# A change to a kernel

A Trainium2 kernel in raw Bass for eight cores. Each change is traced through the code before it is run; then its result is given, and at the end why.

## The inputs

From the reference program:

~~~python
kernel_name = 'mk_seq_preln_d1_jaxref_1024_51de8e'
def setup_inputs(seed: int = 0):
    np.random.seed(seed)
    _w = jnp.asarray
    def _L0_attn_setup():
        import jax, jax.numpy as jnp
        import numpy as np
        B, T, D = (1, 2048, 1024)
        H = 16
        HD = D // H
        WINDOW = 128
        NEG = -10000000000.0
        def _mask(t):
            i = jnp.arange(t)[:, None]
            j = jnp.arange(t)[None, :]
            return ((j <= i) & (j >= i - WINDOW)).astype(jnp.float32)
        def _genetic_fitness(g):
            t = g.shape[2]
            dot = jnp.einsum('bhid,bhjd->bhij', g, g)
            nrm = jnp.linalg.norm(g, axis=-1)
            corr = dot / (nrm[..., :, None] * nrm[..., None, :] + 1e-08)
            corr = jnp.nan_to_num(corr, nan=0.0, posinf=1.0, neginf=-1.0)
            m = _mask(t)[None, None]
            corr = corr * m
            corr = (corr + 1.0) / 2.0
            gene_means = jnp.mean(corr, axis=3)
            denom = gene_means + 0.5
            sum_inv = jnp.sum(1.0 / denom, axis=2, keepdims=True)
            gene_fitness = 1.0 / (denom * sum_inv)
            weighted = corr * gene_fitness[..., None]
            masked = weighted * m + (1.0 - m) * NEG
            return jax.nn.softmax(masked, axis=-1)
        key = jax.random.key(seed)
        ks = jax.random.split(key, 7)
        s = 1.0 / np.sqrt(D)
        return {'x': jax.random.normal(ks[0], (B, T, D), jnp.float32), 'Wg': jax.random.normal(ks[1], (D, D), jnp.float32) * s, 'bg': jax.random.normal(ks[2], (D,), jnp.float32) * 0.01, 'Wv': jax.random.normal(ks[3], (D, D), jnp.float32) * s, 'bv': jax.random.normal(ks[4], (D,), jnp.float32) * 0.01, 'Wo': jax.random.normal(ks[5], (D, D), jnp.float32) * s, 'bo': jax.random.normal(ks[6], (D,), jnp.float32) * 0.01}
    _L0_attn_in = _L0_attn_setup()
    def _L0_ffn_setup():
        import jax, jax.numpy as jnp
        import numpy as np
        import math
        BETA = 0.9
        THRESHOLD = 1.0
        NUM_STEPS = 5
        ALPHA = 2.0
        @jax.custom_vjp
        def spike_fn(u):
            return (u > 0).astype(u.dtype)
        def _spike_fwd(u):
            return (spike_fn(u), u)
        def _spike_bwd(u, g):
            s = jnp.pi / 2.0 * ALPHA * u
            return (g * (ALPHA / 2.0) / (1.0 + s * s),)
        spike_fn.defvjp(_spike_fwd, _spike_bwd)
        key = jax.random.key(seed)
        k1, k2, k3 = jax.random.split(key, 3)
        n_embd = 1024
        x = jax.random.normal(k1, (4, 2048, n_embd), dtype=jnp.float32)
        W_fc = jax.random.normal(k2, (4 * n_embd, n_embd), dtype=jnp.float32) / math.sqrt(n_embd)
        W_proj = jax.random.normal(k3, (n_embd, 4 * n_embd), dtype=jnp.float32) / math.sqrt(4 * n_embd)
        return {'x': x, 'W_fc': W_fc, 'W_proj': W_proj}
    _L0_ffn_in = _L0_ffn_setup()
    _d = {
        "L0_attn_x": _L0_attn_in["x"],
        "L0_attn_Wg": _L0_attn_in["Wg"],
        "L0_attn_bg": _L0_attn_in["bg"],
        "L0_attn_Wv": _L0_attn_in["Wv"],
        "L0_attn_bv": _L0_attn_in["bv"],
        "L0_attn_Wo": _L0_attn_in["Wo"],
        "L0_attn_bo": _L0_attn_in["bo"],
        "L0_ffn_W_fc": _L0_ffn_in["W_fc"],
        "L0_ffn_W_proj": _L0_ffn_in["W_proj"],
    }
    _x0 = _d["L0_attn_x"]
    _d["L0_attn_x"] = jax.random.normal(jax.random.fold_in(jax.random.key(seed), 1), (8, 2048, 1024), dtype=_x0.dtype)
    del _x0
    return _d
~~~

## The kernel

This version passes the check below. Parts that the changes do not touch are left out, as marked.

~~~python
import contextlib
import numpy as np
import ml_dtypes
import concourse.bass as bass
import concourse.mybir as mybir
F32 = mybir.dt.float32
BF16 = mybir.dt.bfloat16
AF = mybir.ActivationFunctionType
ALU = mybir.AluOpType
AX = mybir.AxisListType.X
T, D, H, HD, FF = 2048, 1024, 16, 64, 4096
NT = T // 128
NC = D // 128
NF = FF // 128
BLK = 12288
NX = 7
ND = 32
BETA, THRESHOLD, NUM_STEPS = 0.9, 1.0, 5
CONST_VALS = [0.0, 1.0, 1e-8, 1e-5]
def spike_count(y):
    one, beta = np.float32(THRESHOLD), np.float32(BETA)
    mem, n = np.float32(0.0), 0
    for _ in range(NUM_STEPS):
        reset = np.float32(1.0) if mem - one > 0 else np.float32(0.0)
        mem = np.float32(np.float32(np.float32(beta * mem) + y) - reset * one)
        n += 1 if mem - one > 0 else 0
    return n
def spike_thresholds():
    found = []
    for k in range(1, NUM_STEPS + 1):
        lo, hi = 0, int(np.float32(4.0).view(np.int32))
        while hi - lo > 1:
            mid = (lo + hi) // 2
            if spike_count(np.int32(mid).view(np.float32)) >= k:
                hi = mid
            else:
                lo = mid
        found.append(float(np.int32(lo).view(np.float32)))
    return found
def build_core():
    nc = bass.Bass("TRN2", target_bir_lowering=False)
    xin = nc.dram_tensor("xin", [T, D], F32, kind="ExternalInput")
    wgT = nc.dram_tensor("wgT", [D, D], F32, kind="ExternalInput")
    wvT = nc.dram_tensor("wvT", [D, D], F32, kind="ExternalInput")
    woT = nc.dram_tensor("woT", [D, D], F32, kind="ExternalInput")
    wfcT = nc.dram_tensor("wfcT", [D, FF], F32, kind="ExternalInput")
    wprojT = nc.dram_tensor("wprojT", [FF, D], F32, kind="ExternalInput")
    bgo = nc.dram_tensor("bgo", [2, D], F32, kind="ExternalInput")
    bvp = nc.dram_tensor("bvp", [128, NC], F32, kind="ExternalInput")
    identb = nc.dram_tensor("identb", [128, 128], BF16, kind="ExternalInput")
    onesf = nc.dram_tensor("onesf", [128, 128], F32, kind="ExternalInput")
    onesb = nc.dram_tensor("onesb", [128, 64], BF16, kind="ExternalInput")
    w64 = nc.dram_tensor("w64", [128, 128], BF16, kind="ExternalInput")
    band = nc.dram_tensor("band", [128, 1024], BF16, kind="ExternalInput")
    constsI = nc.dram_tensor("constsI", [128, 4], F32, kind="ExternalInput")
    out = nc.dram_tensor("out", [T, D], F32, kind="ExternalOutput")
    x2d = nc.dram_tensor("x2d", [T, D], F32)
    xtd = nc.dram_tensor("xtd", [NT, 128, D], BF16)
    es = contextlib.ExitStack()
    def sem(name):
        return es.enter_context(nc.semaphore("sem_" + name))
    KB = 1024
    base = (nc.sbuf_base + 63) // 64 * 64
    def at(name, off, n, dt):
        return nc.alloc_sbuf_tensor_at(name, [128, n], dt, offset=base + off)
# ... lines 66 to 115 left out
    w += 4 * KB
    xnT = [at(f"xnT{i if i < 2 else i + 2}", w + 2 * KB * i, 1024, BF16) for i in range(5)]
    xnT = xnT[:2] + xnTc + xnT[2:]
    w += 10 * KB
# ... lines 120 to 139 left out
    x2.append(x2c)
    x2r = [at(f"x2r{i}", w + 4 * KB * i, 1024, F32) for i in range(2)]
    w += 8 * KB
    rec = at("rec", w + 2 * KB, 512, F32)
    x2n = at("x2n", w + 4 * KB, 1024, BF16)
    xt2 = [at(f"xt2{i}", w + 6 * KB * i, 1024, BF16) for i in range(2)]
    ob = [at(f"ob{i}", w + 2 * KB * i, 512, F32) for i in range(3)]
    cnt = [at(f"cnt{i}", w + 6 * KB + KB * i, 512, BF16) for i in range(2)]
    w += 8 * KB
    xT2a = at("xT2a", w, 4096, BF16)
    xT2 = [xT2a, xT2b]
    esb = contextlib.ExitStack()
    psT = [esb.enter_context(nc.psum_tensor(f"psT{i}", [128, 1024], BF16)) for i in range(2)]
    esb.close()
    ps = es.enter_context(nc.psum_tensor("ps", [128, 4096], F32))
    def bank(k, n=1):
        return ps[:, 512 * k:512 * (k + n)]
    SB = [6, 2]
    FB = [6, 7, 2, 3]
    YB = [4, 0]
# ... lines 160 to 179 left out
    s_is, s_sm, s_scl, s_cm, s_cv = sem("is"), sem("sm"), sem("scl"), sem("cm"), sem("cv")
    s_S, s_e, s_m = sem("S"), sem("e"), sem("m")
# ... lines 182 to 189 left out
    s_xT2 = {b: sem(f"xT2{b}") for b in range(1, 4)}
    s_F, s_r, s_h = sem("F"), sem("r"), sem("h")
    s_pj, s_y, s_c, s_o = sem("pj"), sem("y"), sem("c"), sem("o")
    s_x2r = [sem("x2r0"), sem("x2r1")]
    s_out = [sem(f"out{i}") for i in range(3)]
    for i, v in enumerate(CONST_VALS):
        nc.const_aps.register(F32, v, con_sb[:, i:i + 1])
    CST = [(onesb_sb, onesb), (bvp_sb, bvp), (w64_sb, w64)]
    N_CST = 16 * (1 + len(CST))
    TH = spike_thresholds()
    def gT(t, c, r0, n=1):
        a = BLK * (t // 4) + 512 * c + 128 * (t % 4)
        return R1[r0:r0 + 64, a:a + 128 * n]
    def g2T(t, c, r0, n=1):
        a = BLK * (t // 4) + 4096 + 512 * c + 128 * (t % 4)
        return R1[r0:r0 + 64, a:a + 128 * n]
    def turned(t, second):
        a = BLK * (t // 4) + (4096 if second else 0)
        return R1[:, a:a + 4096].rearrange("p (c q) -> p c q", c=NC)[
            :, :, 128 * (t % 4):128 * (t % 4) + 128]
    def vtile(t):
        a = BLK * (t // 4) + 8192 + 1024 * (t % 4)
        return R1[:, a:a + 1024]
    def by_head(tensor, off, row):
        return bass.AP(tensor, off, [[row, 128], [1, H], [0, HD]])
    def heads(ap):
        return ap.rearrange("p (h d) -> p h d", h=H)
    def wfc(k, f):
        src, kk = (wfcA, k) if k < 4 else (wfcB, k - 4)
        return src[:, 4096 * kk + 128 * f:4096 * kk + 128 * f + 128]
    def wproj(f, nh):
        for src, f0, f1 in ((wpA, 0, 8), (wpB, 8, 20), (wpC, 20, 28), (wpD, 28, 32)):
            if f0 <= f < f1:
                return src[:, 1024 * (f - f0) + 512 * nh:1024 * (f - f0) + 512 * nh + 512]
    def hid(f):
        return hA[:, 512 * f:512 * f + 512] if f < 24 else hB[:, 512 * (f - 24):512 * (f - 23)]
    def scores(u):
        ap = bank(SB[u % 2], 2).rearrange("p (a k) -> p a k", a=2)
        return ap[:, :, 128:512] if u < 8 else ap
    def shares(tensor, u):
        ap = tensor[:].rearrange("p (a k) -> p a k", a=2)
        return ap[:, :, 128:512] if u < 8 else ap
    def x_tile(t):
        return xe[t - 2] if 2 <= t < 6 else xa[t % 2]
    def wait_x(engine, t):
        if 2 <= t < 6:
            engine.wait_ge(s_xe[t - 2], 16)
        else:
            engine.wait_ge(s_x[t % 2], 16 * (t // 2 + 1 if t < 2 else t // 2 - 1))
    def gene_bank(t, nh):
        return (1, 4)[nh] if t == 1 else 2 + nh
    def gene_count(t, nh):
        return {(0, 0): 1, (1, 0): 2, (0, 1): 3}.get((t, nh), 2 * t + nh + 1)
    V_ORDER = [(v, 0) for v in range(4)] + [(v, 1) for v in range(4)] + \
        [(v, nh) for v in range(4, NT - 3) for nh in range(2)]
    V_BEHIND = [0, 0, 0, 2, 3, 2, 1, 2, 2, 1, 2, 2, 1, 2, 2, 2]
    V_UNTIL = [sum(V_BEHIND[:t + 1]) for t in range(NT)]
    def values_at(t):
        return range(V_UNTIL[t] - V_BEHIND[t], V_UNTIL[t])
    def v_done(v):
        return V_ORDER.index((v, 1)) + 1
    def value_bank(i):
        return 4 + i % 2
    def wait_turned(engine, t, second):
        if second:
            engine.wait_ge(s_tg2[t % 2], 16 * (t // 2 + 1))
        else:
            engine.wait_ge(s_tg[t % 3], 16 * (t // 3 + 1))
    X2_AT = [tt % 3 for tt in range(12)] + [0, 1, 0, 1]
    def x2_stores(tt):
        return 16 * X2_AT[:tt + 1].count(X2_AT[tt])
    NB = 2 * (NT - 1) + 9 + 1
    def o_chunk(d):
        return d - 5 if 0 <= d - 5 < 2 * NT else None
    def x2_chunk(d):
        return d - 6 if 0 <= d - 6 < 2 * NT else None
    def at_step(d, first):
        return (d - first) // 2 if d >= first and (d - first) % 2 == 0 and \
            (d - first) // 2 < NT else None
    def early_f(d):
        return [2 * (d - ND), 2 * (d - ND) + 1] if d >= ND else []
    N_EARLY = 2 * (NB - ND)
    def sync_program(sp):
        sp.dma_start(out=xa[0][:], in_=xin[0:128, :]).then_inc(s_x[0], 16)
        sp.dma_start(out=con_sb[:], in_=constsI[:]).then_inc(s_con, 16)
        sp.dma_start(out=ident_sb[:], in_=identb[:]).then_inc(s_id, 16)
        sp.dma_start(out=bgB[0:1, :], in_=bgo[0:1, :]).then_inc(s_bg, 16)
        sp.dma_start(out=onesf_sb[:], in_=onesf[:]).then_inc(s_bg, 16)
        sp.dma_start(out=xa[1][:], in_=xin[128:256, :]).then_inc(s_x[1], 16)
        sp.wait_ge(s_wg[0], 16)
        sp.dma_start(out=xe[0][:], in_=xin[256:384, :]).then_inc(s_xe[0], 16)
        sp.dma_start(out=band_sb[:, 0:256], in_=band[:, 0:256]).then_inc(s_bd, 16)
        sp.wait_ge(s_wg[1], 16)
        sp.dma_start(out=xe[1][:], in_=xin[384:512, :]).then_inc(s_xe[1], 16)
        def load_x(t):
            sp.wait_ge(s_xn, t - 1)
            sp.dma_start(out=x_tile(t)[:], in_=xin[128 * t:128 * (t + 1), :]
                         ).then_inc(s_xe[t - 2] if t < 6 else s_x[t % 2], 16)
        load_x(4)
        for t in range(2, NT + 2):
            if t < 5:
                load_x(t + 3)
            elif 5 < t < NT - 2:
                load_x(t + 2)
            if t == 6:
                sp.dma_start(out=band_sb[:, 256:1024], in_=band[:, 256:1024]).then_inc(s_cst, 16)
                for dst, src in CST:
                    sp.dma_start(out=dst[:], in_=src[:]).then_inc(s_cst, 16)
            if t == 8:
                sp.dma_start(out=bo_sb[:], in_=bass.AP(bgo, D, [[0, 128], [1, D]])
                             ).then_inc(s_bo, 16)
            if 2 <= t <= NT + 1:
                q = t - 2
                sp.wait_ge(s_gh, q + 1)
                sp.dma_start_transpose(out=turned(q, False), in_=ghat[q % 3][:]
                                       ).then_inc(s_tg[q % 3], 16)
            if t >= 3:
                q = t - 3
                sp.wait_ge(s_g2, q + 1)
                sp.dma_start_transpose(out=turned(q, True), in_=gh2[q % 2][:]
                                       ).then_inc(s_tg2[q % 2], 16)
        sp.wait_ge(s_g2, NT)
        sp.dma_start_transpose(out=turned(NT - 1, True), in_=gh2[(NT - 1) % 2][:]
                               ).then_inc(s_tg2[(NT - 1) % 2], 16)
        def load_xr(tt):
            if tt >= 2:
                sp.wait_ge(s_x2, 2 * tt - 2)
            sp.dma_start(out=xr[tt % 2][:], in_=xin[128 * tt:128 * (tt + 1), :]
                         ).then_inc(s_xr[tt % 2], 16)
        def load_xT2(b):
            for i in range(2):
                sp.wait_ge(s_xst[i], 16 * 2 * b)
            if b >= 2:
                sp.wait_ge(s_F, NF * (b - 1))
            sp.dma_start(out=xT2[b % 2][:].rearrange("p (t k) -> p t k", t=4),
                         in_=xtd[4 * b:4 * b + 4, :, :].rearrange("t p k -> p t k")
                         ).then_inc(s_xT2[b], 16)
        def load_x2r(tt):
            if tt >= 2:
                sp.wait_ge(s_o, 2 * tt - 2)
            sp.wait_ge(s_x2st[X2_AT[tt]], x2_stores(tt))
            sp.dma_start(out=x2r[tt % 2][:], in_=x2d[128 * tt:128 * (tt + 1), :]
                         ).then_inc(s_x2r[tt % 2], 16)
        def store_xt(tt):
            sp.wait_ge(s_xt2, tt + 1)
            sp.dma_start(out=xtd[tt, :, :], in_=xt2[tt % 2][:]).then_inc(s_xst[tt % 2], 16)
        sp.wait_ge(s_V, 2 * NT - 4)
        sp.wait_ge(s_inv, NT)
        for t in range(NT - 3, NT):
            wait_turned(sp, t, False)
        for t in range(NT - 2, NT):
            wait_turned(sp, t, True)
        load_xr(0)
        load_xr(1)
        for tt in range(NT):
            sp.wait_ge(s_x2, 2 * tt + 2)
            if tt + 2 < NT:
                load_xr(tt + 2)
            sp.dma_start(out=x2d[128 * tt:128 * (tt + 1), :], in_=x2[X2_AT[tt]][:]
                         ).then_inc(s_x2st[X2_AT[tt]], 16)
            if tt - 1 >= 4:
                store_xt(tt - 1)
        store_xt(NT - 1)
        load_xT2(1)
        sp.wait_ge(s_x2n, NT)
        for tt in range(11, NT):
            sp.wait_ge(s_x2st[X2_AT[tt]], x2_stores(tt))
        load_x2r(0)
        load_x2r(1)
        for tt in range(NT):
            if tt % 4 == 0 and tt // 4 + 2 < 4:
                load_xT2(tt // 4 + 2)
            for nh in range(2):
                n = 2 * tt + nh
                sp.wait_ge(s_o, n + 1)
                sp.dma_start(out=out[128 * tt:128 * (tt + 1), 512 * nh:512 * nh + 512],
                             in_=ob[n % 3][:]).then_inc(s_out[n % 3], 16)
            if tt + 2 < NT:
                load_x2r(tt + 2)
        for i in range(3):
            sp.wait_ge(s_out[i], 16 * len(range(i, 2 * NT, 3)))
    def gpsimd_program(gp):
        def load_cols(dst, src, nh, s):
            gp.dma_start(out=dst[:].rearrange("p (c d) -> p c d", c=NC)[:, :, 512 * nh:512 * nh + 512],
                         in_=src[:].rearrange("(c p) d -> p c d", p=128)[:, :, 512 * nh:512 * nh + 512]
                         ).then_inc(s, 16)
        for nh in range(2):
            load_cols(wg_sb, wgT, nh, s_wg[nh])
        gp.wait_ge(s_wg[1], 16)
        load_cols(wv_sb, wvT, 0, s_wv[0])
        gp.wait_ge(s_bd, 16)
        wait_x(gp, 3)
        wait_x(gp, 4)
        load_cols(wv_sb, wvT, 1, s_wv[1])
        def load_wfc(k):
            dst = wfcA[:, 4096 * k:4096 * (k + 1)] if k < 4 else wfcB[:, 4096 * (k - 4):4096 * (k - 3)]
            gp.dma_start(out=dst, in_=wfcT[128 * k:128 * (k + 1), :]).then_inc(s_wfc, 16)
        for t in range(NT):
            if t == NT - 1:
                gp.wait_ge(s_G, 2 * NT)
                load_wfc(0)
                load_wfc(1)
            if 5 <= t < 13:
                c = t - 5
                gp.dma_start(out=wo_sb[:, 1024 * c:1024 * c + 1024],
                             in_=woT[128 * c:128 * c + 128, :]).then_inc(s_wo, 16)
            gp.wait_ge(s_inv, t + 1)
            gp.wait_ge(s_gh, min(t + 2, NT))
            if t >= 2:
                wait_turned(gp, t - 2, True)
            gp.tensor_tensor(heads(gh2[t % 2][:]), heads(ghat[t % 3][:]),
                             by_head(inv_sb, H * t, 256), ALU.mult).then_inc(s_g2, 1)
        gp.wait_ge(s_PV, 4)
        gp.wait_ge(s_Vh, 4)
        load_wfc(2)
        gp.wait_ge(s_PV, 8)
        load_wfc(3)
        gp.wait_ge(s_PV, 12)
        load_wfc(4)
        gp.wait_ge(s_PV, 15)
        load_wfc(5)
        gp.wait_ge(s_PV, 18)
        load_wfc(6)
        gp.wait_ge(s_PV, 21)
        load_wfc(7)
        def load_wproj(dst, f0, f1, s):
            gp.dma_start(out=dst[:].rearrange("p (j d) -> p j d", d=1024),
                         in_=wprojT[128 * f0:128 * f1, :].rearrange("(j p) d -> p j d", p=128)
                         ).then_inc(s, 16)
        gp.wait_ge(s_PV, 28)
        load_wproj(wpA, 0, 8, s_wp[0])
        load_wproj(wpB, 8, 20, s_wp[1])
        gp.wait_ge(s_O, 2 * NT)
        load_wproj(wpC, 20, 28, s_wp[2])
        load_wproj(wpD, 28, 32, s_wp[3])
    def tensor_program(te):
        def turn(dst, src):
            for c in range(NC):
                mm = te.transpose(dst[:, 128 * c:128 * c + 128], src[:, 128 * c:128 * c + 128],
                                  ident_sb[:])
            return mm
        def turn_x(t):
            te.wait_ge(s_xn, t + 1)
            if t > 0:
                te.wait_ge(s_xT, t)
            turn(psT[0], xn[t % 2]).then_inc(s_trx, 1)
        def value_half(v, nh, at_bank):
            for k in range(NC):
                mm = te.matmul(bank(at_bank), xnT[v % NX][:, 128 * k:128 * k + 128],
                               wv_sb[:, 1024 * k + 512 * nh:1024 * k + 512 * nh + 512],
                               start=(k == 0), stop=(k == NC - 1))
            return mm
        def values(i):
            v, nh = V_ORDER[i]
            if v == 0:
                te.wait_ge(s_wv[nh], 16)
            if i == 0:
                te.wait_ge(s_g, 4)
            if i >= 2:
                te.wait_ge(s_vev, i - 1)
            value_half(v, nh, value_bank(i)).then_inc(s_V, 1)
        def last_values(v, nh):
            if v == NT - 3 and nh == 0:
                te.wait_ge(s_cv, 2)
            elif v == NT - 2:
                te.wait_ge(s_vev, 2 * NT - 5 + nh)
            elif v == NT - 1:
                te.wait_ge(s_vh, nh + 1)
            value_half(v, nh, nh).then_inc(s_Vh if v >= NT - 2 else s_V, 1)
        def genes(t, nh):
            if nh == 0:
# ... lines 461 to 469 left out
            for k in range(NC):
                mm = te.matmul(bank(gene_bank(t, nh)), xnT[t % NX][:, 128 * k:128 * k + 128],
                               wg_sb[:, 1024 * k + 512 * nh:1024 * k + 512 * nh + 512],
                               start=(k == 0), stop=(k == NC - 1))
            mm.then_inc(s_G, 1)
        def window(q):
            te.wait_ge(s_gh, q + 1)
            if q == 0:
                te.wait_ge(s_bs, 1)
            for nh in range(2):
                if q > 0:
                    te.wait_ge(s_pw, 2 * q - 1 + nh)
                    te.matmul(bank(6 + nh), bandm[:, 0:128],
                              ghat[(q - 1) % 3][:, 512 * nh:512 * nh + 512],
                              start=True, stop=False)
                te.matmul(bank(6 + nh), bandm[:, 128:256],
                          ghat[q % 3][:, 512 * nh:512 * nh + 512],
                          start=(q == 0), stop=True).then_inc(s_W, 1)
# ... lines 488 to 490 left out
        for nh in range(2):
            mm = te.matmul(bank(4 + nh), onesf_sb[0:1, :], bgB[0:1, 512 * nh:512 * nh + 512],
                           start=True, stop=True)
        mm.then_inc(s_bm, 1)
        def constant_row(nh):
            if nh == 0:
                te.wait_ge(s_xT, NT)
                te.wait_ge(s_bvr, 1)
                te.wait_ge(s_wo, 16 * NC)
            for c in range(NC):
                mm = te.matmul(bank(nh), bvrep[:, 128 * c:128 * c + 128],
                               wo_sb[:, 1024 * c + 512 * nh:1024 * c + 512 * nh + 512],
                               start=(c == 0), stop=(c == NC - 1))
            mm.then_inc(s_cm, 1)
        genes(0, 0)
        turn_x(1)
# ... lines 507 to 551 left out
        def score(u):
# ... lines 553 to 566 left out
            if qa > 0:
                for a in range(2):
                    te.matmul(bank(b0 + a)[:, 0:128], gT(qa - 1, p, 64 * a), g2T(qa, p, 64 * a),
                              start=True, stop=True)
            for a in range(2):
                te.matmul(bank(b0 + a)[:, 128:384], gT(qa, p, 64 * a), g2T(qa, p, 64 * a, 2),
                          start=True, stop=True)
            for a in range(2):
                mm = te.matmul(bank(b0 + a)[:, 384:512], gT(qa + 1, p, 64 * a),
                               g2T(qa + 1, p, 64 * a), start=True, stop=True)
            mm.then_inc(s_S, 1)
        def weigh(d, what, dst, s):
            for k in range(2):
# ... lines 580 to 583 left out
                def lhs(t, a):
                    if what == "ones":
                        return onesb_sb[:]
                    return vtile(t)[:, 128 * p + 64 * a:128 * p + 64 * a + 64]
# ... lines 588 to 593 left out
                        te.matmul(dst[64 * a:64 * a + 64, c0:c0 + 128], lhs(qa - 1, a),
                                  e[:, 512 * a:512 * a + 128], start=False, stop=False,
                                  tile_position=(0, 64 * a))
                for a in range(2):
                    mm = te.matmul(dst[64 * a:64 * a + 64, c0 + 128:c0 + 256], lhs(qa + 1, a),
                                   e[:, 512 * a + 384:512 * a + 512], start=False, stop=True,
                                   tile_position=(0, 64 * a))
            mm.then_inc(s, 1)
        def first_matrix(F):
            b, f = F // NF, F % NF
            if F == 0:
                te.wait_ge(s_wfc, 16 * NC)
            if f == 0:
                if b == 0:
                    te.wait_ge(s_xt2, 4)
                else:
                    te.wait_ge(s_xT2[b], 16)
            if F >= 4:
                te.wait_ge(s_r, F - 3)
            elif F == 0:
                te.wait_ge(s_e, 2 * ND)
            for k in range(NC):
                if b == 0:
                    rhs = xT2a[:, 512 * k:512 * k + 512]
                else:
                    rhs = xT2[b % 2][:].rearrange("p (t k q) -> p t k q", t=4, k=NC)[:, :, k, :]
                mm = te.matmul(bank(FB[F % 4]), wfc(k, f), rhs, start=(k == 0),
                               stop=(k == NC - 1))
            mm.then_inc(s_F, 1)
        def second_matrix(b):
            for tti in range(4):
                tt = 4 * b + tti
                y0 = YB[tt % 2]
                if tt == 0:
                    te.wait_ge(s_pv, ND)
                    te.wait_ge(s_ln, ND)
                if tt == 1:
                    te.wait_ge(s_x2, 2 * NT)
                    te.wait_ge(s_xt2, NT)
                if tt >= 2:
                    te.wait_ge(s_y, 2 * tt - 2)
                order = [(f, nh) for f in range(NF) for nh in range(2)]
                if tt == NT - 1:
                    order = [(f, nh) for nh in range(2) for f in range(NF)]
                for f, nh in order:
                    if tti == 0 and nh == 0:
                        te.wait_ge(s_h, NF * b + f + 1)
                    if tt == 0 and nh == 0 and f in (0, 8, 20, 28):
                        te.wait_ge(s_wp[(0, 8, 20, 28).index(f)], 16)
                    mm = te.matmul(bank(y0 + nh), hid(f)[:, 128 * tti:128 * tti + 128],
                                   wproj(f, nh), start=(f == 0), stop=(f == NF - 1))
                    if f == NF - 1:
                        mm.then_inc(s_pj, 1)
        score(0)
        score(1)
        last_values(NT - 3, 1)
        for d in range(NB):
            oc = o_chunk(d)
            if oc is not None:
                tt, nh = oc // 2, oc % 2
                g = tt // 2
                te.wait_ge(s_pv, 4 * (g + 1))
                if tt > 0:
                    te.wait_ge(s_x2, 2 * tt - 1 + nh)
                else:
                    te.wait_ge(s_ch, 2)
                    te.wait_ge(s_vh, 3 + nh)
                if nh == 1 and tt >= 2:
                    te.wait_ge(s_xt2, tt - 1)
                te.matmul(bank(nh), w64_sb[:], cvh[:, 512 * nh:512 * nh + 512], start=True,
                          stop=False)
                for c in range(NC):
                    mm = te.matmul(bank(nh),
                                   pvT[g % 2][:, 256 * c + 128 * (tt % 2):256 * c + 128 * (tt % 2) + 128],
                                   wo_sb[:, 1024 * c + 512 * nh:1024 * c + 512 * nh + 512],
                                   start=False, stop=(c == NC - 1))
                mm.then_inc(s_O, 1)
            if d < ND and 2 * d + 2 < 2 * ND:
                score(2 * d + 2)
            tt = at_step(d, 9)
            if tt is not None:
                te.wait_ge(s_x2n, tt + 1)
                te.wait_ge(s_x2, min(2 * NT, 2 * tt + 4))
                turn(psT[1], x2n).then_inc(s_t2, 1)
            if d < ND:
                if 2 * d + 3 < 2 * ND:
# ... lines 680 to 683 left out
                if d > 0:
                    te.wait_ge(s_ln, d)
                else:
                    te.wait_ge(s_vev, 2 * NT - 6)
                if d == 1:
                    te.wait_ge(s_vev, 2 * NT - 4)
                weigh(d, "ones", bank(5), s_den)
                if d > 0:
                    te.wait_ge(s_pv, d)
                weigh(d, "v", bank(4), s_PV)
            for f in early_f(d):
                first_matrix(f)
        for b in range(4):
            for f in range(NF):
                if b > 0 or f >= N_EARLY:
                    first_matrix(NF * b + f)
            second_matrix(b)
    def vector_program(ve):
        def stats(t):
            src = x_tile(t)
            wait_x(ve, t)
            if t >= 2:
                ve.wait_ge(s_mv, t - 1)
            for i in range(2):
                ve.bn_stats(st6[t % 2][:, 6 * i:6 * i + 6], src[:, 512 * i:512 * i + 512]
                            ).then_inc(s_bn, 1)
            ve.wait_ge(s_bn, 2 * t + 2)
            ve.bn_aggr(mv[:, 2 * (t % 4):2 * (t % 4) + 2], st6[t % 2][:]).then_inc(s_mv, 1)
        def shift(t):
            m = mv[:, 2 * (t % 4):2 * (t % 4) + 1]
            ve.wait_ge(s_rs, t + 1)
            ve.scalar_tensor_tensor(m, m, -1.0, rstd[:, t % 4:t % 4 + 1], ALU.mult, ALU.mult
                                    ).then_inc(s_nm, 1)
        stats(0)
# ... lines 718 to 720 left out
        def added(t, nh):
            ve.wait_ge(s_G, gene_count(t, nh))
            if t >= 2:
                ve.wait_ge(s_sq, t - 1)
                ve.wait_ge(s_gh, t - 1)
            ve.tensor_tensor(g_sb[t % 2][:, 512 * nh:512 * nh + 512], bank(gene_bank(t, nh)),
                             bgB[:, 512 * nh:512 * nh + 512], ALU.add).then_inc(s_g, 1)
        def lengths(t):
            ve.wait_ge(s_sq, t + 1)
            ve.tensor_reduce(ssq[:, 16 * (t % 2):16 * (t % 2) + 16], heads(gsq[:]), AX, ALU.add
                             ).then_inc(s_ssq, 1)
        def unit_genes(t):
            ve.wait_ge(s_rq, t + 1)
            if t >= 3:
                ve.wait_ge(s_W, 2 * (t - 1))
                ve.wait_ge(s_g2, t - 2)
                wait_turned(ve, t - 3, False)
            ve.tensor_tensor(heads(ghat[t % 3][:]), heads(g_sb[t % 2][:]),
                             by_head(rq, 16 * (t % 2), 32), ALU.mult).then_inc(s_gh, 1)
        def products(q):
            for nh in range(2):
                ve.wait_ge(s_W, 2 * q + nh + 1)
                ve.wait_ge(s_ge, q)
                ve.tensor_tensor(prod[:, 512 * nh:512 * nh + 512], bank(6 + nh),
                                 ghat[q % 3][:, 512 * nh:512 * nh + 512], ALU.mult
                                 ).then_inc(s_pw, 1)
        def summed(q):
            ve.wait_ge(s_pw, 2 * q + 2)
            if q >= 2:
                ve.wait_ge(s_inv, q - 1)
            ve.tensor_reduce(gene[:, 16 * (q % 2):16 * (q % 2) + 16], heads(prod[:]), AX, ALU.add
                             ).then_inc(s_ge, 1)
        ve.wait_ge(s_bb, 1)
# ... lines 754 to 762 left out
        ve.wait_ge(s_bd, 16)
        ve.tensor_scalar(bandm[:], band_sb[:, 0:256], 1.0 / (2 * T), None, ALU.mult
                         ).then_inc(s_bs, 1)
        unit_genes(0)
# ... lines 767 to 811 left out
        for nh in range(2):
            ve.wait_ge(s_cm, nh + 1)
            if nh == 0:
                ve.wait_ge(s_V, v_done(NT - 5))
            ve.tensor_tensor(cvec[:, 512 * nh:512 * nh + 512], bank(nh),
                             bo_sb[:, 512 * nh:512 * nh + 512], ALU.add).then_inc(s_cv, 1)
        ve.wait_ge(s_is, 1)
        ve.tensor_reduce(isum[:], ps[:, 512 * 6:512 * 6 + 256].rearrange("p (t h) -> p h t", h=H),
                         AX, ALU.add).then_inc(s_sm, 1)
        ve.wait_ge(s_sm, 1)
        ve.reciprocal(irec[:], isum[:]).then_inc(s_sm, 1)
        ve.wait_ge(s_sm, 2)
        for a in range(2):
            ve.tensor_scalar(scale2[64 * a:64 * a + 64, :],
                             irec[64 * a:64 * a + 64, :].rearrange("p (c a) -> p a c", a=2)[:, a, :],
                             0.5, None, ALU.mult).then_inc(s_sm, 1)
        ve.wait_ge(s_sm, 4)
        def scaled(u):
            g, p = u // 8, u % 8
            if g % 2 == 0 and u < 2 * ND:
                if p == 0:
                    for t in range(2 * g, 2 * g + 4):
                        wait_turned(ve, t, False)
                a = BLK * (g // 2) + 512 * p
                ve.tensor_scalar(R1[:, a:a + 512], R1[:, a:a + 512], scale2[:, p:p + 1], None,
                                 ALU.mult).then_inc(s_scl, 1)
        for u in range(4):
            scaled(u)
        def masked(u):
            ve.wait_ge(s_e, u + 1)
            e = shares(e_sb[u % 4], u)
            ve.tensor_tensor(e, e, shares(band_sb, u), ALU.mult).then_inc(s_m, 1)
        def squared(F):
            b, f = F // NF, F % NF
            ve.wait_ge(s_r, F + 1)
            if f == 0 and b > 0:
                ve.wait_ge(s_pj, 8 * b)
            ve.tensor_tensor(hid(f), frb[F % 3][:], frb[F % 3][:], ALU.mult).then_inc(s_h, 1)
        for d in range(NB):
            if d < ND:
# ... lines 852 to 855 left out
            oc = x2_chunk(d)
            if oc is not None:
                tt, nh = oc // 2, oc % 2
                ve.wait_ge(s_O, oc + 1)
                ve.wait_ge(s_xr[tt % 2], 16 * (tt // 2 + 1))
                if tt >= 3:
                    ve.wait_ge(s_x2st[X2_AT[tt]], x2_stores(tt) - 16)
                ve.tensor_tensor(x2[X2_AT[tt]][:, 512 * nh:512 * nh + 512], bank(nh),
                                 xr[tt % 2][:, 512 * nh:512 * nh + 512], ALU.add).then_inc(s_x2, 1)
            for f in early_f(d - 1):
                squared(f)
            if 0 < d <= ND:
# ... lines 868 to 870 left out
                    ve.wait_ge(s_V, 2 * NT - 4)
                elif q == 4:
                    ve.wait_ge(s_Vh, 4)
                ve.wait_ge(s_rec, q + 1)
                ve.wait_ge(s_PV, q + 1)
                if g >= 2 and q % 4 == 0:
                    ve.wait_ge(s_O, 4 * (g - 1))
                ve.tensor_tensor(pvT[g % 2][:, 512 * (q % 4):512 * (q % 4) + 512], bank(4), rec[:],
                                 ALU.mult).then_inc(s_pv, 1)
            if 1 <= d <= 4:
                n = d - 1
                ve.wait_ge(s_Vh, n + 1)
                ve.wait_ge(s_cv, 2)
                ve.tensor_copy(vtile(NT - 2 + n // 2)[:, 512 * (n % 2):512 * (n % 2) + 512],
                               bank(n % 2)).then_inc(s_vh, 1)
            if d == 2:
                ve.tensor_copy(cvh[:], cvec[:]).then_inc(s_ch, 1)
            if d == 3:
                ve.wait_ge(s_ch, 1)
                ve.tensor_tensor(cvh[64:128, :], cvec[64:128, :], cvh[64:128, :], ALU.subtract
                                 ).then_inc(s_ch, 1)
            tt = at_step(d, 7)
            if tt is not None:
                ve.wait_ge(s_x2, 2 * tt + 2)
                if tt >= 2:
                    ve.wait_ge(s_mv2, tt - 1)
                else:
                    ve.wait_ge(s_mv, NT)
                for i in range(2):
                    ve.bn_stats(st6[tt % 2][:, 6 * i:6 * i + 6], x2[X2_AT[tt]][:, 512 * i:512 * i + 512]
                                ).then_inc(s_bn2, 1)
                ve.wait_ge(s_bn2, 2 * tt + 2)
                ve.bn_aggr(mv[:, 2 * (tt % 4):2 * (tt % 4) + 2], st6[tt % 2][:]).then_inc(s_mv2, 1)
            tt = at_step(d, 8)
            if tt is not None:
                ve.wait_ge(s_rs2, tt + 1)
                if tt > 0:
                    ve.wait_ge(s_t2, tt)
                ve.tensor_scalar(x2n[:], x2[X2_AT[tt]][:], mv[:, 2 * (tt % 4):2 * (tt % 4) + 1],
                                 rstd[:, tt % 4:tt % 4 + 1], ALU.subtract, ALU.mult
                                 ).then_inc(s_x2n, 1)
        def spikes(tt, nh):
            n = 2 * tt + nh
            y = bank(YB[tt % 2] + nh)
            ve.wait_ge(s_pj, n + 1)
            ve.tensor_scalar(cnt[n % 2][:], y, TH[0], None, ALU.is_gt).then_inc(s_c, 1)
            for k in range(1, NUM_STEPS):
                ve.wait_ge(s_c, 4 * n + k)
                if k == 1 and n > 0:
                    ve.wait_ge(s_o, n)
                op = ve.scalar_tensor_tensor(cnt[(n + k) % 2][:], y, TH[k], cnt[(n + k - 1) % 2][:],
                                             ALU.is_gt, ALU.add)
                op.then_inc(s_c if k < NUM_STEPS - 1 else s_y, 1)
            ve.wait_ge(s_y, n + 1)
            ve.wait_ge(s_x2r[tt % 2], 16 * (tt // 2 + 1))
            if n >= 3:
                ve.wait_ge(s_out[n % 3], 16 * (n // 3))
            ve.scalar_tensor_tensor(ob[n % 3][:], cnt[(n + NUM_STEPS - 1) % 2][:], 1.0 / NUM_STEPS,
                                    x2r[tt % 2][:, 512 * nh:512 * nh + 512], ALU.mult, ALU.add
                                    ).then_inc(s_o, 1)
        for f in early_f(NB - 1):
            squared(f)
        for b in range(4):
            for f in range(NF):
                if b > 0 or f >= N_EARLY:
                    squared(NF * b + f)
            if b == 0:
                for i in range(2):
                    ve.wait_ge(s_xst[i], 16 * 6)
                ve.wait_ge(s_t2, NT)
            for tti in range(4):
                for nh in range(2):
                    spikes(4 * b + tti, nh)
    def scalar_program(sc):
        sc.wait_ge(s_con, 16)
        def rstd_of(t, s_in, s_mid, s_done):
            sc.wait_ge(s_in, t + 1)
            sc.activation(lnv[:, t % 4:t % 4 + 1], mv[:, 2 * (t % 4) + 1:2 * (t % 4) + 2], AF.Ln,
                          bias=1e-5).then_inc(s_mid, 1)
            sc.wait_ge(s_mid, t + 1)
            sc.activation(rstd[:, t % 4:t % 4 + 1], lnv[:, t % 4:t % 4 + 1], AF.Exp, scale=-0.5
                          ).then_inc(s_done, 1)
        def out_x(t):
            sc.wait_ge(s_trx, t + 1)
            if t >= NX:
                sc.wait_ge(s_V, v_done(t - NX))
            sc.activation(xnT[t % NX][:], psT[0][:], AF.Identity).then_inc(s_xT, 1)
        def out_v(i):
            v, nh = V_ORDER[i]
            sc.wait_ge(s_V, i + 1)
            sc.activation(vtile(v)[:, 512 * nh:512 * nh + 512], bank(value_bank(i)),
                          AF.Identity).then_inc(s_vev, 1)
        def normed(t):
            sc.wait_ge(s_nm, t + 1)
            if t >= 2:
                sc.wait_ge(s_trx, t - 1)
            sc.activation(xn[t % 2][:], x_tile(t)[:], AF.Identity,
                          bias=mv[:, 2 * (t % 4):2 * (t % 4) + 1], scale=rstd[:, t % 4:t % 4 + 1]
                          ).then_inc(s_xn, 1)
        rstd_of(0, s_mv, s_lv, s_rs)
        normed(0)
        out_x(0)
        sc.wait_ge(s_bm, 1)
        sc.activation(bgB[:], bank(4, 2), AF.Identity).then_inc(s_bb, 1)
        rstd_of(1, s_mv, s_lv, s_rs)
        normed(1)
        def unit(t):
            sc.wait_ge(s_ssq, t + 1)
            sc.activation(lnq[:], ssq[:, 16 * (t % 2):16 * (t % 2) + 16], AF.Ln, bias=1e-8
                          ).then_inc(s_lq, 1)
            sc.wait_ge(s_lq, t + 1)
            sc.activation(rq[:, 16 * (t % 2):16 * (t % 2) + 16], lnq[:], AF.Exp, scale=-0.5
                          ).then_inc(s_rq, 1)
        def inverse(q):
            ln = lni[:, 16 * (q % 2):16 * (q % 2) + 16]
            sc.wait_ge(s_ge, q + 1)
            sc.activation(ln, gene[:, 16 * (q % 2):16 * (q % 2) + 16], AF.Ln, bias=1.0
                          ).then_inc(s_li, 1)
            sc.wait_ge(s_li, q + 1)
            sc.activation(inv_sb[:, H * q:H * (q + 1)], ln, AF.Exp, scale=-1.0
                          ).then_inc(s_inv, 1)
        def squares(t):
            sc.wait_ge(s_g, 4 if t == 1 else 2 * t + 2 if t else 3)
            if t > 0:
                sc.wait_ge(s_ssq, t)
            sc.activation(gsq[:], g_sb[t % 2][:], AF.Square).then_inc(s_sq, 1)
# ... lines 997 to 1045 left out
        def last_v(nh):
            sc.wait_ge(s_V, 2 * (NT - 3) + nh + 1)
            sc.activation(vtile(NT - 3)[:, 512 * nh:512 * nh + 512], bank(nh), AF.Identity
                          ).then_inc(s_vev, 1)
        def exps(u):
            sc.wait_ge(s_S, u + 1)
            if u == 0:
                sc.wait_ge(s_xn, NT)
            if u >= 4:
                sc.wait_ge(s_PV, u // 2 - 1)
            sc.activation(shares(e_sb[u % 4], u), scores(u), AF.Exp).then_inc(s_e, 1)
        def relu(F):
            sc.wait_ge(s_F, F + 1)
            if F == 0:
                sc.wait_ge(s_x2st[2], x2_stores(11))
            if F >= 3:
                sc.wait_ge(s_h, F - 2)
            sc.activation(frb[F % 3][:], bank(FB[F % 4]), AF.Relu).then_inc(s_r, 1)
        def out_t(tt):
            sc.wait_ge(s_t2, tt + 1)
            if tt < 4:
                dst = xT2a[:].rearrange("p (c q) -> p c q", c=NC)[:, :, 128 * tt:128 * tt + 128]
                sc.activation(dst, psT[1][:].rearrange("p (c q) -> p c q", c=NC), AF.Identity
                              ).then_inc(s_xt2, 1)
            else:
                if tt >= 6:
                    sc.wait_ge(s_xst[tt % 2], 16 * ((tt - 4) // 2))
                sc.activation(xt2[tt % 2][:], psT[1][:], AF.Identity).then_inc(s_xt2, 1)
        for d in range(NB):
            if d < ND:
                exps(2 * d)
                if at_step(d, 10) is not None:
                    out_t(at_step(d, 10))
                exps(2 * d + 1)
# ... lines 1080 to 1082 left out
            if 0 < d <= ND:
                q = d - 1
                sc.wait_ge(s_den, q + 1)
                if q > 0:
                    sc.wait_ge(s_pv, q)
                else:
                    sc.wait_ge(s_inv, NT)
                    for t in range(NT - 3, NT):
                        wait_turned(sc, t, False)
                    sc.wait_ge(s_g2, NT)
                sc.activation(rec[:], bank(5), AF.Ln).then_inc(s_ln, 1)
                sc.wait_ge(s_ln, q + 1)
                sc.activation(rec[:], rec[:], AF.Exp, scale=-1.0).then_inc(s_rec, 1)
            tt = at_step(d, 8)
            if tt is not None:
                rstd_of(tt, s_mv2, s_lv2, s_rs2)
            if d >= ND - 1 and at_step(d, 9) is not None:
                out_t(at_step(d, 9))
            for f in early_f(d):
                relu(f)
        for F in range(N_EARLY, 4 * NF):
            relu(F)
    block = es.enter_context(nc.Block())
# ... lines 1106 to 1111 left out
def prep_inputs(xb, Wg, bg, Wv, bv, Wo, bo, W_fc, W_proj):
    bf = ml_dtypes.bfloat16
    f32 = np.float32
    j = np.arange(128)[:, None]
    i = np.arange(128)[None, :]
    band = np.concatenate([i <= j, i >= j], axis=1).astype(f32)
    return {
# ... lines 1119 to 1130 left out
        "band": np.tile(band, (1, 4)).astype(bf),
        "constsI": np.tile(np.array([CONST_VALS], dtype=f32), (128, 1)),
# ... lines 1133 to 1151 left out
~~~

## The check

Each version is built for the chip and then run in the instruction-level simulator with its race detector on. The run must end, and the outputs must be finite and agree with the reference within bounds. A version can fail by a data race, a semaphore race, a deadlock, NaN or inf, wrong values, a read of memory that it has not written, or a refusal by the build. The simulator fills memory that was never written with NaN and refuses most reads of bytes that still belong to an earlier tile. The race detector takes semaphore waits and drains, with what follows from them, as order. Queue order serves between TensorE's matmuls and transposes, except in the row-tile case below; on another engine it does not order a compute instruction's write after an earlier compute instruction's read, whatever the distance. It also counts as data races, when nothing orders them, two engines on one PSUM bank and 32-partition quadrant, reads included; two matmuls from different row tiles of one tiling mode into one bank and quadrant; and two Pool instructions in which different Q7 cores both read or both write the same 16 partitions, the cores being counted from each operand's start partition. A wait on an engine's compute instruction covers its earlier compute instructions. Most reads of SBUF or PSUM bytes last written under another tensor's name are refused, padding included.

## Change 1, to the kernel above

~~~diff
--- before.py
+++ after.py
@@ -269,6 +269,13 @@
     def early_f(d):
         return [2 * (d - ND), 2 * (d - ND) + 1] if d >= ND else []
     N_EARLY = 2 * (NB - ND)
+    N_PART = 2 * NT + 1
+    def part(n):
+        if n < 2 * NT - 1:
+            return n // 2, n % 2, 0, 512
+        return NT - 1, 1, 256 * (n - 2 * NT + 1), 256 * (n - 2 * NT + 2)
+    def part_bank(n):
+        return YB[part(n)[0] % 2] + part(n)[1] if n < N_PART - 1 else FB[2]
     def sync_program(sp):
         sp.dma_start(out=xa[0][:], in_=xin[0:128, :]).then_inc(s_x[0], 16)
         sp.dma_start(out=con_sb[:], in_=constsI[:]).then_inc(s_con, 16)
@@ -359,15 +366,15 @@
         for tt in range(NT):
             if tt % 4 == 0 and tt // 4 + 2 < 4:
                 load_xT2(tt // 4 + 2)
-            for nh in range(2):
-                n = 2 * tt + nh
+            for n in range(2 * tt, 2 * tt + 2 if tt < NT - 1 else N_PART):
+                nh, q0, q1 = part(n)[1:]
                 sp.wait_ge(s_o, n + 1)
-                sp.dma_start(out=out[128 * tt:128 * (tt + 1), 512 * nh:512 * nh + 512],
-                             in_=ob[n % 3][:]).then_inc(s_out[n % 3], 16)
+                sp.dma_start(out=out[128 * tt:128 * (tt + 1), 512 * nh + q0:512 * nh + q1],
+                             in_=ob[n % 3][:, q0:q1]).then_inc(s_out[n % 3], 16)
             if tt + 2 < NT:
                 load_x2r(tt + 2)
         for i in range(3):
-            sp.wait_ge(s_out[i], 16 * len(range(i, 2 * NT, 3)))
+            sp.wait_ge(s_out[i], 16 * len(range(i, N_PART, 3)))
     def gpsimd_program(gp):
         def load_cols(dst, src, nh, s):
             gp.dma_start(out=dst[:].rearrange("p (c d) -> p c d", c=NC)[:, :, 512 * nh:512 * nh + 512],
@@ -632,10 +639,19 @@
                     te.wait_ge(s_xt2, NT)
                 if tt >= 2:
                     te.wait_ge(s_y, 2 * tt - 2)
-                order = [(f, nh) for f in range(NF) for nh in range(2)]
-                if tt == NT - 1:
-                    order = [(f, nh) for nh in range(2) for f in range(NF)]
-                for f, nh in order:
+                if tt >= NT - 2:
+                    for n in range(2 * tt, 2 * tt + 2 if tt == NT - 2 else N_PART):
+                        nh, q0, q1 = part(n)[1:]
+                        if n == N_PART - 1:
+                            te.wait_ge(s_r, 4 * NF)
+                        for f in range(NF):
+                            mm = te.matmul(bank(part_bank(n))[:, q0:q1],
+                                           hid(f)[:, 128 * tti:128 * tti + 128],
+                                           wproj(f, nh)[:, q0:q1], start=(f == 0),
+                                           stop=(f == NF - 1))
+                        mm.then_inc(s_pj, 1)
+                    continue
+                for f, nh in [(f, nh) for f in range(NF) for nh in range(2)]:
                     if tti == 0 and nh == 0:
                         te.wait_ge(s_h, NF * b + f + 1)
                     if tt == 0 and nh == 0 and f in (0, 8, 20, 28):
@@ -909,24 +925,25 @@
                 ve.tensor_scalar(x2n[:], x2[X2_AT[tt]][:], mv[:, 2 * (tt % 4):2 * (tt % 4) + 1],
                                  rstd[:, tt % 4:tt % 4 + 1], ALU.subtract, ALU.mult
                                  ).then_inc(s_x2n, 1)
-        def spikes(tt, nh):
-            n = 2 * tt + nh
-            y = bank(YB[tt % 2] + nh)
+        def spikes(n):
+            tt, nh, q0, q1 = part(n)
+            y = bank(part_bank(n))[:, q0:q1]
             ve.wait_ge(s_pj, n + 1)
-            ve.tensor_scalar(cnt[n % 2][:], y, TH[0], None, ALU.is_gt).then_inc(s_c, 1)
+            ve.tensor_scalar(cnt[n % 2][:, q0:q1], y, TH[0], None, ALU.is_gt).then_inc(s_c, 1)
             for k in range(1, NUM_STEPS):
                 ve.wait_ge(s_c, 4 * n + k)
                 if k == 1 and n > 0:
                     ve.wait_ge(s_o, n)
-                op = ve.scalar_tensor_tensor(cnt[(n + k) % 2][:], y, TH[k], cnt[(n + k - 1) % 2][:],
-                                             ALU.is_gt, ALU.add)
+                op = ve.scalar_tensor_tensor(cnt[(n + k) % 2][:, q0:q1], y, TH[k],
+                                             cnt[(n + k - 1) % 2][:, q0:q1], ALU.is_gt, ALU.add)
                 op.then_inc(s_c if k < NUM_STEPS - 1 else s_y, 1)
             ve.wait_ge(s_y, n + 1)
             ve.wait_ge(s_x2r[tt % 2], 16 * (tt // 2 + 1))
             if n >= 3:
                 ve.wait_ge(s_out[n % 3], 16 * (n // 3))
-            ve.scalar_tensor_tensor(ob[n % 3][:], cnt[(n + NUM_STEPS - 1) % 2][:], 1.0 / NUM_STEPS,
-                                    x2r[tt % 2][:, 512 * nh:512 * nh + 512], ALU.mult, ALU.add
+            ve.scalar_tensor_tensor(ob[n % 3][:, q0:q1], cnt[(n + NUM_STEPS - 1) % 2][:, q0:q1],
+                                    1.0 / NUM_STEPS,
+                                    x2r[tt % 2][:, 512 * nh + q0:512 * nh + q1], ALU.mult, ALU.add
                                     ).then_inc(s_o, 1)
         for f in early_f(NB - 1):
             squared(f)
@@ -938,9 +955,8 @@
                 for i in range(2):
                     ve.wait_ge(s_xst[i], 16 * 6)
                 ve.wait_ge(s_t2, NT)
-            for tti in range(4):
-                for nh in range(2):
-                    spikes(4 * b + tti, nh)
+            for n in range(8 * b, 8 * b + 8 if b < 3 else N_PART):
+                spikes(n)
     def scalar_program(sc):
         sc.wait_ge(s_con, 16)
         def rstd_of(t, s_in, s_mid, s_done):
~~~

### Trace

1. The hunks, in order.
- Hunk 1 adds `N_PART = 33`, `part(n)` and `part_bank(n)`, using `YB = [4, 0]` and `FB[2] = 2`.
- Hunk 2, SP: stores become one per part, columns `q0:q1` of `ob[n % 3]` into `out`; waits on `s_o`, increments `s_out`.
- Hunk 2 also, SP: final `s_out` waits counted over 33 parts.
- Hunk 3, TensorE `second_matrix`: tiles 14 and 15 run part by part into `bank(part_bank(n))[:, q0:q1]`; new wait `s_r >= 128`; increments `s_pj`.
- Hunk 4, VectorE `spikes(n)`: slices `y`, `cnt`, `ob`, `x2r` by `q0:q1`; `s_pj`, `s_c`, `s_o`, `s_y`, `s_out`.
- Hunk 5, VectorE: loop over `n`, nine parts for b = 3.

2. Values of `part` and `part_bank`.
- n = 0: (0, 0, 0, 512), bank 4. n = 1: bank 5. n = 2, 3: banks 0, 1.
- n = 28, 29: tile 14, banks 4, 5. n = 30: (15, 0, 0, 512), bank 0.
- n = 31: 256·(31−32+1) = 0, so (15, 1, 0, 256), bank 0 + 1 = 1.
- n = 32: (15, 1, 256, 512), bank `FB[2]` = 2.
Parts 31 and 32 together cover columns 512..1023 of tile 15, in two separate banks.

3. `s_pj` counts. Tiles 0..13 use the f-major order and increment at f = 31 for nh = 0, then nh = 1: 28 in all. Parts 28..32 bring 29..33. `spikes(n)` waits `s_pj >= n + 1`, at most 33. `squared` waits `s_pj >= 8 * b`, at most 24, which tile 11 reaches. The Trainium skill, "PSUM — Partial Sum Buffer", states that matmuls start and complete in program order, so value n + 1 means the group of part n is complete.

4. Waits skipped by `continue`. The old inner loop held `s_h` (under `tti == 0`) and `s_wp` (under `tt == 0`). Tiles 14 and 15 have tti = 2 and 3, so neither ever fired for them. Tile 12 waits `s_h >= 96 + f + 1` up to 128, earlier in the TensorE stream, which orders every `hid(f)` write before these reads. The `s_y` wait stands above the new branch and still executes.

5. Does TensorE overwrite a bank VectorE still reads? `spikes(n)` increments `s_y` on its last read of `y`, so `s_y` = n + 1 covers part n.
- Tile 14 waits `s_y >= 26`: parts 24, 25 (tile 12, banks 4, 5) are read. It writes 4 and 5 while VectorE may read banks 0, 1 for parts 26, 27.
- Tile 15 waits `s_y >= 28`: parts 26, 27 (banks 0, 1) are read. It writes bank 0 while VectorE may read 4 or 5.
- Part 31 writes bank 1 while VectorE may read banks 4, 5 or 0.
- Part 32 writes bank 2 while VectorE may read banks 4, 5, 0 or 1.
In tile 14's new order VectorE may read bank 4 (`s_pj >= 29`) during writes to bank 5; the banks differ. No pair shares a bank.

6. Bank 2 for part 32: who used it last? `first_matrix(F)` writes `FB[F % 4]`; bank 2 belongs to F % 4 = 2, last F = 126. ScalarE `relu(126)` reads it and brings `s_r` to 127; `relu(127)` brings 128. The new line `te.wait_ge(s_r, 4 * NF)` waits for 128. Is 128 reached? `N_EARLY` = 2·(40 − 32) = 16; `early_f` gives F = 0..15 and the last loop F = 16..127: 128 increments, all from ScalarE. `relu(127)` needs `s_F >= 128` and `s_h >= 125`, both produced before tile 12's matmuls finish, so no cycle. ScalarE has no PSUM access after `relu(127)`, so VectorE's reads of bank 2 meet no other reader; they follow it through `s_r`, then `s_pj >= 33`. The name `psT[1]` may overlay some bank of `ps`; VectorE reads only columns 256..511 of bank 2, which part 32's matmuls have just written through `ps`.

7. Accumulation flags. Part 31 starts with `start=(f == 0)` in bank 1 and part 32 likewise in bank 2, at byte 1024 of the bank. The same skill page states that a first matmul clears the written-bits of the whole bank holding its output and then overwrites its own columns. Each bank holds one open group, so no partial sum is lost. Shapes: `hid(f)` slice [128, 128], `wproj(f, nh)[:, q0:q1]` [128, 256], output [128, 256] fp32 inside one bank. `wproj` returns a slice, and slicing it gives columns 512 + q0.. of block f, as `x2r` and `out` are indexed.

8. `s_c` counts. Each part adds 4: the `tensor_scalar` and k = 1, 2, 3. Wait `4n + k`: for n = 32, 129..132, with 128 before it. Each wait names the immediately preceding instruction.

9. `cnt` hazards across parts. Part n writes `cnt[n % 2]`, then alternates; the closing op reads `cnt[(n + 4) % 2] = cnt[n % 2]`.
- First op of n = 31 writes `cnt[1][0:256]`. Its last reader was k = 4 of part 30, covered by the earlier `s_y >= 31` wait.
- k = 1 of n = 31 writes `cnt[0][0:256]`, read by part 30's closing op: `s_o >= 31` closes it.
- n = 32 works in columns 256..511: `cnt[0]` there was last read by part 30's closing op, covered by the `s_o >= 31` wait already passed; `cnt[1]` at k = 1 follows `s_o >= 32`.
Every read in a part falls on columns written within that part. Each `scalar_tensor_tensor` has at most one PSUM input, and the bf16 slices start at byte 512, which is aligned.

10. `ob` and `s_out`. n = 30 uses `ob[0]`, waits `s_out[0] >= 160`: stores 0, 3, ..., 27 are ten. n = 31 uses `ob[1]`, waits 160: stores 1..28. n = 32 uses `ob[2]`, 32 // 3 = 10, waits 160: stores 2..29. Can a later store fill such a count? Store n needs `s_o >= n + 1`, which follows the wait on `s_out[n % 3]`, so one store per semaphore is in flight. Store 31 reads `ob[1][:, 0:256]`, store 32 `ob[2][:, 256:512]`, both just written. Their destinations, columns 512..767 and 768..1023, are disjoint. Final waits: `range(i, 33, 3)` has 11 entries for each i, 176, matching 11 stores each.

11. `x2r`. `load_x2r(tt)` waits `s_o >= 2tt − 2`; for tt = 15 that is 28, parts up to 27 (tile 13, `x2r[1]`), with numbering unchanged below 31. Parts 30..32 wait `s_x2r[1] >= 128`: loads 1, 3, ..., 15 are eight. SP issues `load_x2r(15)` at tt = 13, before it blocks on later stores. `load_xT2` depends on `s_F` and `s_xst`, untouched.

12. Deadlock at the tail. TensorE's tile 15 needs `s_y >= 28`, which needs `s_pj >= 28`, produced earlier. VectorE's parts need stores n − 3, which need `s_o >= n − 2`. The chain only points backwards. The omitted parts of `score` and `weigh` precede `first_matrix(0)` and do not decide these banks.

13. Weighing. Counts agree, each part has its own bank, and values are summed in the same f order as before. The riskiest new access is part 32's write into bank 2 after ScalarE's read in `relu(126)`, closed by `te.wait_ge(s_r, 4 * NF)`. The version is expected to pass.

Verdict before the run: it passes the check (chance of passing: 92 in 100).

### Result

The version passed the check. It also gave the right result on a Trainium2 chip.

## Why change 1 passed

A near version failed with a data race:

~~~text
PsumBankConflict: PSUM bank conflict (core 0): DVE READ(ps) and the earlier PE WRITE(ps) both use PSUM bank 1, partitions 0-31, and nothing orders them: the earlier instruction is PE instruction #4317 and engine DVE is only synchronized with PE instructions through #4289.
Prior Instruction I-5664 :  PE Matmult out=[dt.float32@ps_set+768:[[4096, 128], [1, 256]]] in=[dt.bfloat16@wpC_76_set+7936:[[8192, 128], [1, 256]], dt.bfloat16@hB_112_set+1920:[[4096, 128], [1, 128]]] start_tensor_calc=False stop_tensor_calc=False tile_size=(128, 128) tile_position=(0, 0) 
[cut]
~~~

From that version to this one:

~~~diff
--- before.py
+++ after.py
@@ -275,4 +275,6 @@
             return n // 2, n % 2, 0, 512
         return NT - 1, 1, 256 * (n - 2 * NT + 1), 256 * (n - 2 * NT + 2)
+    def part_bank(n):
+        return YB[part(n)[0] % 2] + part(n)[1] if n < N_PART - 1 else FB[2]
     def sync_program(sp):
         sp.dma_start(out=xa[0][:], in_=xin[0:128, :]).then_inc(s_x[0], 16)
@@ -641,6 +643,8 @@
                     for n in range(2 * tt, 2 * tt + 2 if tt == NT - 2 else N_PART):
                         nh, q0, q1 = part(n)[1:]
+                        if n == N_PART - 1:
+                            te.wait_ge(s_r, 4 * NF)
                         for f in range(NF):
-                            mm = te.matmul(bank(y0 + nh)[:, q0:q1],
+                            mm = te.matmul(bank(part_bank(n))[:, q0:q1],
                                            hid(f)[:, 128 * tti:128 * tti + 128],
                                            wproj(f, nh)[:, q0:q1], start=(f == 0),
@@ -924,5 +928,5 @@
         def spikes(n):
             tt, nh, q0, q1 = part(n)
-            y = bank(YB[tt % 2] + nh)[:, q0:q1]
+            y = bank(part_bank(n))[:, q0:q1]
             ve.wait_ge(s_pj, n + 1)
             ve.tensor_scalar(cnt[n % 2][:, q0:q1], y, TH[0], None, ALU.is_gt).then_inc(s_c, 1)
~~~

The exposed place is the last half tile. Parts 31 and 32 cover columns 0..255 and 256..511 of `nh = 1` in tile 15, and VectorE starts `spikes(31)` at `s_pj >= 32` while TensorE is still accumulating part 32.

The deciding rule comes from the Trainium skill, "PSUM — Partial Sum Buffer", and the message applies the same one: two engines on one bank and quadrant collide even at disjoint columns.

The near version used `bank(y0 + nh)`, bank 0 + 1 = 1, for both parts. The message shows a DVE read against a PE write in bank 1. The write covers 256 columns at `ps_set+768` = 512 + 256, which is part 32, from `wpC` at 7936 = 1024·7 + 768 and `hB` at 1920 = 512·3 + 384, so f = 27. That is the 28th matmul of the group, and 4317 − 4289 = 28. VectorE is thus ordered only up to the last matmul of part 31, the one that brings `s_pj` to 32, which places the read of bank 1 in `spikes(31)`.

`part_bank` closes this by sending part 32 to `FB[2]` = 2. Bank 2 was last read by `relu(126)`. `te.wait_ge(s_r, 4 * NF)` orders that read, though tile 12's wait `s_h >= 128` already implies it through `squared(127)`, which waits `s_r >= 128`. The near version lacks both `part_bank` and the new wait; no run with `part_bank` alone is shown.

The trace in hindsight. Step 5 decided it: part 31 in bank 1, part 32 in bank 2, so VectorE's reads never share a bank with the open group. Step 13 ranked the wait `te.wait_ge(s_r, 4 * NF)` as the closing line, but the near run ties the fault to the bank choice in `part_bank`; that wait is already implied by `s_h >= 128` at tile 12. Step 6 left open which banks `psT[1]` overlays, and step 12 set aside the left-out lines of `score` and `weigh`; the pass shows neither trips the check.

To carry over. When a matmul output is split by columns so that VectorE can read one piece while TensorE still accumulates the next, check that the pieces lie in different PSUM banks, since disjoint columns of one bank and quadrant still collide. For a borrowed bank, find its last reader and the wait that orders it before the new write.
